# A change to a kernel

A Trainium2 kernel in raw Bass. Each change is traced through the code before it is run; then its result is given, and at the end why.

## The inputs

The reference program's inputs, by name, type and shape:

~~~text
x: float32 [128, 32, 512]
itok_B_0_23: int32 [128]
itok_B_0_7: int32 [128]
L0_cond_W: float32 [512, 512]
L0_cond_b: float32 [512]
L0_cond_lora_As: float32 [32, 512, 16]
L0_cond_lora_Bs: float32 [32, 16, 512]
L0_ffn_W_gate: float32 [1376, 512]
L0_ffn_W_up: float32 [1376, 512]
L0_ffn_W_down: float32 [512, 1376]
L1_cond_W: float32 [512, 512]
L1_cond_Wr: float32 [8, 512]
L1_cond_A: float32 [8, 16, 512]
L1_cond_B: float32 [8, 512, 16]
L1_ffn_W_base: float32 [512, 512]
L1_ffn_b_base: float32 [512]
L1_ffn_W_router: float32 [8, 512]
L1_ffn_A: float32 [8, 16, 512]
L1_ffn_B: float32 [8, 512, 16]
~~~

## The kernel

This version passes the check below. Parts that the changes do not touch are left out, as marked.

~~~python
import concourse.bass as bass
from concourse import mybir
F32 = mybir.dt.float32
F32R = mybir.dt.float32r
I32 = mybir.dt.int32
ALU = mybir.AluOpType
ACT = mybir.ActivationFunctionType
AXX = mybir.AxisListType.X
P = 128
TOK = 512
LANG_BIAS = 5.0
SCALING = 2.0
DMA = 16
def plain(ap):
    return ap.bitcast(F32)
def build(nc, x, slots, langs, w0, b0, ab_table, w_gate, w_up, w_down, wb1, rhs2, ra1, b2t, b1, out):
    NT, KC, _, _ = x.shape
    D = KC * P
    NF = w_gate.shape[0]
    NP = NF // 2
    NS = NT // 2
    n_batch = slots.shape[0] * slots.shape[1]
    SEQ = NT * TOK // n_batch
    R = 16
    GB = P // R
    GT = GB * SEQ
    NG = TOK // GT
    E = P // R
    LH = E + E * R
    TC = TOK // P
# ... lines 31 to 33 left out
    def region(nbytes):
        start = at[0]
        at[0] += (nbytes + 31) // 32 * 32
        return start
    def sb(name, shape, dt, offset):
        return nc.alloc_sbuf_tensor_at(name, [P] + list(shape), dt, offset=offset)
    W = 4
    ROW = TOK * W
    N_W = 12
    N_OP = 8
# ... lines 44 to 53 left out
    def within(start, nbytes):
        o[0], o[1] = start, start + nbytes
    def work(name, shape, dt):
        n = W
        for s in shape:
            n *= s
        h = sb(name, shape, dt, o[0])
        o[0] += (n + 31) // 32 * 32
        assert o[0] <= o[1], name
        return h
# ... lines 64 to 126 left out
    m2_hi = work("m2_hi", [KC + 1, D], F32R)
    m2_lo_at = o[0]
    m2_lo = work("m2_lo", [KC + 1, D], F32R)
    wb1_sb = sb("wb1", [KC + 1, D], F32, m2_lo_at)
    rhs2_sb = sb("rhs2", [KC, D + LH], F32, rhs2_lo_at)
    xt_hi = work("xt_hi", [KC, 2 * LH], F32R)
    xt_lo = work("xt_lo", [KC, 2 * LH], F32R)
    ra2 = work("ra2", [LH], F32)
# ... lines 135 to 168 left out
    before = work("before", [E, E], F32)
# ... lines 170 to 181 left out
    banks = [nc.alloc_psum_tensor(f"bank{i}", [P, TOK], F32) for i in range(8)]
    acc, ring = banks[:KC], banks[KC:]
    bank_a, bank_y, bank_w, bank_z = (banks[i::4] for i in range(4))
    c_dram = nc.dram_tensor("c_scratch", list(x.shape), F32, kind="Internal").ap()
    x2_dram = nc.dram_tensor("x2_scratch", list(x.shape), F32, kind="Internal").ap()
    wgu_dram = nc.dram_tensor("wgu_scratch", [NF, 8, P, 4 * P], F32, kind="Internal").ap()
    wd_dram = nc.dram_tensor("wd_scratch", [NP, 8, P, 4 * P], F32, kind="Internal").ap()
    ws_dram = nc.dram_tensor("ws_scratch", [2, P, 4 * P], F32, kind="Internal").ap()
    sem = nc.alloc_semaphore
# ... lines 191 to 218 left out
    pe_acc, pe_ring = sem("pe_acc"), sem("pe_ring")
    pe_slot = sem("pe_slot")
    ay_done, yz_done, p7s_done = sem("ay_done"), sem("yz_done"), sem("p7s_done")
    silu1_done, silu2_done = sem("silu1_done"), sem("silu2_done")
    gc21_done, gc22_done = sem("gc21_done"), sem("gc22_done")
    h1_done, h2_done = sem("h1_done"), sem("h2_done")
    day_done, dyz_done, dp7s_done, wx_done = (sem(f"{n}_done") for n in ("day", "dyz", "dp7s", "wx"))
    dp7x_done, dz22_done = sem("dp7x_done"), sem("dz22_done")
    out11_done, out12_done, out21_done, out22_done = (sem(f"out{n}_done") for n in (11, 12, 21, 22))
    x_hi, x_lo = sem("x_hi"), sem("x_lo")
    l_hi, l_lo = sem("l_hi"), sem("l_lo")
    w0_hi_done, w0_lo_done = sem("w0_hi_done"), sem("w0_lo_done")
    a_hi_done = sem("a_hi_done")
    b_hi_done, b_lo_done = sem("b_hi_done"), sem("b_lo_done")
    lh_hi_done, lh_lo_done = sem("lh_hi_done"), sem("lh_lo_done")
    c_closed, l_closed = sem("c_closed"), sem("l_closed")
    act_freed, dve_freed = sem("act_freed"), sem("dve_freed")
    fold_hi_done, fold_lo_done = sem("fold_hi_done"), sem("fold_lo_done")
    m2_eye_done, m2_hi_done, xt_hi_done = sem("m2_eye_done"), sem("m2_hi_done"), sem("xt_hi_done")
    rows_done = sem("rows_done")
    dve_chain = sem("dve_chain")
    diff_done, expo_done, picked_done = sem("diff_done"), sem("expo_done"), sem("picked_done")
    hg_done = [sem(f"hg_done{i}") for i in range(2)]
    hg1t_done, hgt_hi_done = sem("hg1t_done"), sem("hgt_hi_done")
    def nth(t, m=KC - 1):
        return t * KC + m + 1
    c_ring = [("a", 0, g, "dve") for g in range(NG)] + [("h", 0, 0, "dve")]
    c_ring += [("a", 1, g, "dve") for g in range(NG)]
    for t in range(NT):
        if 0 < t < NT - 1:
            c_ring += [("a", t + 1, g, "dve") for g in range(NG)]
        if t + 1 < NT:
            c_ring += [("h", t + 1, 0, "dve")]
    l_ring = []
    for i in range(KC + 1):
        l_ring += [("wide", i, 0, "dve"), ("slim", i, 0, "dve" if i < KC else "act")]
    l_ring += [("rx", 0, c, "act") for c in range(TC)] + [("rx", 1, c, "act") for c in range(TC)]
    l_ring += [("th", 0, 0, "dve"), ("rh", 0, 0, "dve"), ("rh", 0, 1, "dve"), ("th", 0, 1, "dve")]
    l_ring += [("th", 1, 0, "dve"), ("rh", 1, 0, "dve"), ("rh", 1, 1, "dve")]
    l_ring += [("rx", 2, c, "act") for c in range(TC)] + [("th", 1, 1, "dve")]
    for t in range(1, NT):
        if t + 1 < NT:
            l_ring += [("th", 0, t + 1, "dve"), ("rh", t + 1, 0, "dve"), ("rh", t + 1, 1, "dve")]
        if t + 2 < NT:
            l_ring += [("rx", t + 2, c, "act") for c in range(TC)]
        if t + 1 < NT:
            l_ring += [("th", 1, t + 1, "dve")]
    ring_order = c_ring + l_ring
    ring_at = {use[:3]: n for n, use in enumerate(ring_order)}
    freed_at = []
    n_freed = {"act": 0, "dve": 0}
    for use in ring_order:
        n_freed[use[3]] += 1
        freed_at.append((act_freed if use[3] == "act" else dve_freed, n_freed[use[3]]))
    ring_bank_at = [n % 4 for n in range(len(c_ring))] + [n % 4 for n in range(len(l_ring))]
    def ring_bank(*use):
        return ring[ring_bank_at[ring_at[use]]]
    def ring_full(*use):
        return ring_at[use] + 1
    def ring_freed(*use):
        return freed_at[ring_at[use]]
    hgt_turn = {use[1:3]: n + 1 for n, use in enumerate([u for u in l_ring if u[0] == "th"])}
# ... lines 281 to 287 left out
    IDENT, MASK, BEFORE, EXPERT = 3, 6, 8, 9
    W_ORDER = [1, 2, 4, 5, 6, 7, 3]
# ... lines 290 to 293 left out
    def d_due(t, m):
        n, q = len(d_steps) + 1, KC * t + m
        return range(n * q // d_points, n * (q + 1) // d_points) if q < d_points else range(0)
    def dt_stores(r):
        return len([n for n in range(len(d_steps)) if n % 4 == r])
    def pairs_of(g):
        return min(2, NP - 2 * g)
    ORDER = [1, 7, 6, 2, 5, 4, 3]
# ... lines 302 to 306 left out
    N_SLOT = len(slot_order)
    slot_at = {use: n for n, use in enumerate(slot_order)}
    N_G = 7 * NF
    LEAD = 10
    def w_moves(n):
        return n // N_W + 1
    def slot_n(s, *use):
        return N_SLOT * s + slot_at[use]
    D_ORDER = ORDER
    def op_n(s, i, p):
        return (len(D_ORDER) * s + D_ORDER.index(i)) * NP + p
    op_order = [(i, p) for i in D_ORDER for p in range(NP)]
    op_source = {1: h11, 6: h11, 2: h21, 7: h_t3, 5: h12, 4: h_t3, 3: h22}
    C_ORDER = [1, 2, 3, 7, 5, 6, 4]
    cop_source = {1: c11, 6: c11, 2: c21, 7: c_t3, 5: c12, 4: c21, 3: c22}
    def cop_n(s, q, i):
        return (2 * s + q) * 7 + C_ORDER.index(i) + 1
    cop_order = [(q, i) for q in range(2) for i in C_ORDER]
    def cop_due(t, m):
        part = {(NT - 2, 1): (0, 4), (NT - 2, 2): (4, 7), (NT - 1, 1): (7, 11), (NT - 1, 2): (11, 14)}.get((t, m), (0, 0))
        return cop_order[part[0]:part[1]]
    def l_slot(t):
        return t % 3
    def g_views(n):
        j, i = divmod(n, 7)
        i = ORDER[i]
        r = j % 2
        src = {1: wg_raw[r][:, 0:2, :], 2: wg_raw[r][:, 2:4, :], 4: wu_raw[r][:, 2:4, :],
               5: gs[r][0], 6: gs[r][1], 7: gs[r][2], 3: gs[r][3]}[i]
        hi, lo = (wring[n % N_W][:, half:half + 2 * P].rearrange("p (q c) -> p q c", q=2) for half in (0, 2 * P))
        return hi, lo, src[:, :, :]
    def d_views(n):
        if n == len(d_steps):
            src = wd_raw[n_groups % 2][:, 0, 0, :].rearrange("p (b c) -> p b c", b=2)
            return dt_[n % 4][:, :, 0, :], dt_[n % 4][:, :, 1, :], src
        g, i = d_steps[n]
        c, r = pairs_of(g), wd_raw[g % 2]
        src = {1: r[:, 0:c, 0, 0:2 * P], 2: r[:, 0:c, 1, 0:2 * P], 4: r[:, 0:c, 1, 2 * P:],
               5: ds[0][:, 0:c, :], 6: ds[1][:, 0:c, :], 7: ds[2][:, 0:c, :], 3: ds[3][:, 0:c, :]}[i]
        return dt_[n % 4][:, 0:c, 0, :], dt_[n % 4][:, 0:c, 1, :], src
    S_OF = {5: 1, 6: 2, 7: 3, 3: 4}
    fold_parts = [("wb1", i) for i in range(KC + 1)] + [("rhs2", k) for k in range(KC)]
    FOLD_BEHIND = dict(zip((20, 21, 25, 27, 28, 29, 30, 31, 33), fold_parts))
    def fold_views(which, i):
        if which == "wb1":
            return wb1_sb[:, i, :], m2_hi[:, i, :], m2_lo[:, i, :]
        return rhs2_sb[:, i, :], rhs2_hi[:, i, :], rhs2_lo[:, i, :]
    COP_BEHIND = dict(zip((11, 13, 14, 15, 16, 19, 20, 25, 27, 28, 29, 30, 31, 33), range(len(cop_order))))
    def sync_program(e):
        def load_x(t, ks=range(KC)):
            for k in ks:
                if k == 0 and t >= 2:
                    e.wait_ge(x_lo, nth(t - 2))
                e.dma_start(x_raw[t % 2][:, k, :], x[t, k]).then_inc(x_in[t % 2][k], DMA)
        def load_gate_up(j):
            if j >= 2:
                e.wait_ge(g_lo_done, 7 * (j - 1))
                e.wait_ge(gs_done, 4 * (j - 1))
            elif j == 0:
                e.wait_ge(x_lo, nth(NT - 2))
            e.dma_start(wg_raw[j % 2][:, :, :], w_gate[j]).then_inc(wg_in[j % 2], DMA)
            e.dma_start(wu_raw[j % 2][:, :, :], w_up[j]).then_inc(wu_in[j % 2], DMA)
        def store_gate_up(n):
            j, i = divmod(n, 7)
            e.wait_ge(g_lo_done, n + 1)
            e.dma_start(wgu_dram[j, ORDER[i]], plain(wring[n % N_W][:, :])).then_inc(w_moved[n % N_W], DMA)
        def load_c(s, q):
            if (s, q) != (0, 0):
                e.wait_ge(cop_lo_done, cop_n(s, q, C_ORDER[0]) - 1)
            for o_ in range(2):
                e.wait_ge(c_stored[o_], DMA * 2 * (2 * s + 2))
            e.dma_start(c11[:, :], c_dram[2 * s, q]).then_inc(cst_in[0], DMA)
            e.dma_start(c12[:, :], c_dram[2 * s + 1, q]).then_inc(cst_in[1], DMA)
            e.dma_start(c21[:, :], c_dram[2 * s, 2 + q]).then_inc(cst_in[2], DMA)
            e.dma_start(c22[:, :], c_dram[2 * s + 1, 2 + q]).then_inc(cst_in[3], DMA)
        def load_slot(n):
# ... lines 383 to 394 left out
            src = {"g": wgu_dram[a, b] if kind == "g" else None, "d": wd_dram[b, a] if kind == "d" else None,
                   "s": ws_dram[a] if kind == "s" else None}[kind]
            e.dma_start(plain(wring[n % N_W][:, :]), src).then_inc(w_moved[n % N_W], DMA)
        def load_down(g):
            if g >= 2:
                e.wait_ge(dt_lo_done, d_turn[g - 2, 3] + 1)
            if g < n_groups:
                n = pairs_of(g)
                src = w_down[4 * g * P:(4 * g + 2 * n) * P, :].rearrange("(r k p) d -> p r k d", r=n, k=2)
                e.dma_start(wd_raw[g % 2][:, 0:n, :, :], src).then_inc(wd_in[g % 2], DMA)
            else:
                e.dma_start(wd_raw[g % 2][:, 0, 0, :], w_down[2 * NP * P:NF * P, :]).then_inc(wd_in[g % 2], DMA)
        def store_down(n):
            e.wait_ge(dt_lo_done, n + 1)
            if n == len(d_steps):
                e.dma_start(ws_dram.rearrange("b p f -> p b f"),
                            plain(dt_[n % 4][:, :, :, :]).rearrange("p b h c -> p b (h c)")).then_inc(ws_stored, DMA)
                return
            g, i = d_steps[n]
            c = pairs_of(g)
            e.dma_start(wd_dram[2 * g:2 * g + c, i].rearrange("r p f -> p r f"),
                        plain(dt_[n % 4][:, 0:c, :, :]).rearrange("p r h c -> p r (h c)")).then_inc(dt_stored[n % 4], DMA)
        def extras(s, pos):
            if pos == slot_at["g", NF - 1, 1] and s + 1 < NS:
# ... lines 419 to 456 left out
        def load_unit(t):
            for n in ("c11", "c12", "c21", "c22"):
                for mp in range(2):
                    e.wait_ge(x2_stored[n, mp], DMA * (t // 2 + 1))
            if t in (1, 2):
                e.wait_ge(pe_slot, NS * N_SLOT)
            if t >= 3:
                e.wait_ge(l_closed, nth(t - 3))
                e.wait_ge(pe_acc, nth(NT + t - 3))
            for k in range(KC):
                e.dma_start(raw[l_slot(t)][:, k, :], x2_dram[t, k]).then_inc(raw_in[l_slot(t)][k], DMA)
# ... lines 468 to 509 left out
    def pool_program(e):
        def gather(t):
            for g in range(NG):
                col = NG * t + g
                if t > 0:
                    e.wait_ge(pe_ring, ring_full("a", t - 1, g))
                    e.wait_ge(b_lo_done, col - NG + 1)
                else:
                    e.wait_ge(rows_done, 1)
                e.indirect_dma_start(
                    out=ab[g][:, :], out_offset=None, in_=ab_table,
                    in_offset=bass.IndirectOffsetOnAxis(ap=row_i[:, col:col + 1], axis=0),
                ).then_inc(ab_in[g], DMA)
# ... lines 523 to 554 left out
        def t3_t1(s, p):
            n = NP * s + p
            e.wait_ge(h2_done, NF * s + 2 * p + 2)
            e.wait_ge(h1_done, NF * s + 2 * p + 2)
            if s > 0:
                e.wait_ge(op_lo_done, op_n(s - 1, 4, p) + 1)
            e.tensor_tensor(h_t3[p][:, :], h22[p][:, :], h12[p][:, :], ALU.subtract).then_inc(t3_done, 1)
            e.wait_ge(t3_done, n + 1)
            e.tensor_tensor(h12[p][:, :], h12[p][:, :], h11[p][:, :], ALU.subtract).then_inc(t1_done, 1)
        def t2(s, p):
            e.wait_ge(t1_done, NP * s + p + 1)
            e.wait_ge(op_lo_done, op_n(s, 1, p) + 1)
            e.tensor_tensor(h11[p][:, :], h22[p][:, :], h12[p][:, :], ALU.subtract).then_inc(t2_done, 1)
        def t4(s, p):
            e.wait_ge(t2_done, NP * s + p + 1)
            e.wait_ge(op_lo_done, op_n(s, 7, p) + 1)
            e.tensor_tensor(h_t3[p][:, :], h21[p][:, :], h11[p][:, :], ALU.subtract).then_inc(t4_done, 1)
# ... lines 572 to 618 left out
        e.wait_ge(ra1_in, DMA)
        e.tensor_copy(xt_hi[:, :, 0:LH], ra1_sb[:, :, :]).then_inc(pool_late_hi, 1)
        e.wait_ge(pool_late_hi, 1)
        e.tensor_tensor(xt_lo[:, :, 0:LH], ra1_sb[:, :, :], plain(xt_hi[:, :, 0:LH]),
# ... lines 623 to 625 left out
        e.wait_ge(pool_late_hi, 2)
        e.tensor_tensor(b2_lo[:, :], b2_raw[:, :], plain(b2_hi[:, :]), ALU.subtract).then_inc(pool_late, 1)
    def act_program(e):
        def split_x(t):
            for k in range(KC):
                e.wait_ge(x_in[t % 2][k], DMA * (t // 2 + 1))
                if k == 0 and t >= 2:
                    e.wait_ge(pe_acc, nth(t - 2))
                e.activation(xa_hi[t % 2][:, k, :], x_raw[t % 2][:, k, :], ACT.Copy).then_inc(x_hi, 1)
                if t == 0:
                    e.wait_ge(w0_in[k], DMA)
                    e.activation(w0_hi[:, k, :], w0_raw[:, k, :], ACT.Copy).then_inc(w0_hi_done, 1)
        def turn_a(t):
            for g in range(NG):
                e.wait_ge(pe_ring, ring_full("a", t, g))
                if t > 0:
                    e.wait_ge(pe_ring, ring_full("h", t - 1, 0))
                bank = ring_bank("a", t, g)
                e.activation(a_hi[:, g, :, :], bank[:, :].rearrange("p (k c) -> p k c", k=KC),
                             ACT.Copy).then_inc(a_hi_done, 1)
                e.wait_ge(ab_in[g], DMA * (t + 1))
                if t > 1:
                    e.wait_ge(pe_acc, nth(t - 2))
                e.activation(b_hi[t % 2][:, g, :], ab[g][:, D:2 * D], ACT.Copy).then_inc(b_hi_done, 1)
        def lora_in(t):
            e.wait_ge(dve_freed, ring_freed("h", t, 0)[1])
            if t > 1:
                e.wait_ge(pe_acc, nth(t - 2))
            e.activation(lh_hi[t % 2][:, :], h_masked[:, :], ACT.Copy).then_inc(lh_hi_done, 1)
        def close_c(t, m):
            e.wait_ge(pe_acc, nth(t, m))
            n = 2 * t + m // 2
            if n > 0:
                e.wait_ge(c_stored[m % 2], DMA * n)
            e.activation(c_out[m % 2][:, :], acc[m][:, :], ACT.Identity, bias=b0_sb[:, m:m + 1]).then_inc(c_closed, 1)
        def gate_up_hi(n):
            j, i = divmod(n, 7)
            i = ORDER[i]
            hi, _, src = g_views(n)
            if i in S_OF:
                e.wait_ge(gs_done, 4 * j + {7: 1, 5: 2, 6: 3, 3: 4}[i])
            else:
                e.wait_ge((wu_in if i == 4 else wg_in)[j % 2], DMA * (j // 2 + 1))
            if n >= N_W:
                e.wait_ge(pe_slot, n - N_W + 1)
                e.wait_ge(w_moved[n % N_W], DMA * w_moves(n - N_W))
            e.activation(hi, src, ACT.Copy).then_inc(g_hi_done, 1)
        def down_hi(n):
            hi, _, src = d_views(n)
# ... lines 675 to 682 left out
            if n >= 4:
                e.wait_ge(dt_stored[n % 4], DMA * (n // 4))
            e.activation(hi, src, ACT.Copy).then_inc(dt_hi_done, 1)
        def cop_split(s, q, i):
            n = 2 * s + q
# ... lines 688 to 695 left out
            else:
                e.wait_ge({4: c_t4_done, 5: c_t1_done, 6: c_t2_done, 7: c_t3_done}[i], n + 1)
            e.activation(cop_hi[i][:, q, :], cop_source[i][:, :], ACT.Copy).then_inc(cop_hi_done, 1)
        def op_split(s, i, p):
            n = op_n(s, i, p)
# ... lines 701 to 709 left out
            else:
                e.wait_ge({4: t4_done, 5: t1_done, 6: t2_done, 7: t3_done}[i], NP * s + p + 1)
            e.activation(op_hi[n % N_OP][:, :], op_source[i][p][:, :], ACT.Copy).then_inc(op_hi_done, 1)
        def begin_y(s, j):
            b, n = j % 2, NF * s + j
            e.wait_ge(pe_slot, slot_n(s, "g", j, 1) + 1)
            if j >= 2:
                e.wait_ge(gc21_done, n - 1)
            elif s > 0:
                e.wait_ge(out21_done, 2 * (s - 1) + b + 1)
            e.activation(bank_y[b][:, :], bank_a[b][:, :], ACT.Copy).then_inc(ay_done, 1)
        def copy_7(s, j):
            b, n = j % 2, NF * s + j
            e.wait_ge(pe_slot, slot_n(s, "g", j, 7) + 1)
            if n >= 2:
                e.wait_ge(h1_done, n - 1)
            e.activation(p7s[b][:, :], bank_w[b][:, :], ACT.Copy).then_inc(p7s_done, 1)
        def begin_z(s, j):
            b = j % 2
            e.wait_ge(pe_slot, slot_n(s, "g", j, 6) + 1)
            if j < 2 and s > 0:
                e.wait_ge(out12_done, 2 * (s - 1) + b + 1)
            e.activation(bank_z[b][:, :], bank_y[b][:, :], ACT.Copy).then_inc(yz_done, 1)
        def silu1(s, j):
            n = NF * s + j
            e.wait_ge(pe_slot, slot_n(s, "g", j, 2) + 1)
            if n >= 2:
                e.wait_ge(h1_done, n - 1)
            e.activation(s1[j % 2][:, :], bank_a[j % 2][:, :], ACT.Silu).then_inc(silu1_done, 1)
        def silu2(s, j):
            n = NF * s + j
            e.wait_ge(pe_slot, slot_n(s, "g", j, 3) + 1)
            if n >= 2:
                e.wait_ge(h2_done, n - 1)
            if s > 0 and j < 2:
                e.wait_ge(x2_stored["c12", j], DMA * s)
            e.activation(s2[j % 2][:, :], bank_z[j % 2][:, :], ACT.Silu).then_inc(silu2_done, 1)
        def h10_split(s, t):
            e.wait_ge(h1_done if t == 0 else h2_done, NF * (s + 1))
            if s > 0:
                e.wait_ge(pe_slot, slot_n(s - 1, "s", 0, 0) + 1)
            e.activation(h10_hi[t][:, :], (s1, s2)[t][0][:, :], ACT.Copy).then_inc(h10_hi_done, 1)
        def down_begin_y(s, mp):
            e.wait_ge(pe_slot, slot_n(s, "d", 1, NP - 1) + 1)
            e.wait_ge(gc21_done, NF * (s + 1))
            e.activation(bank_y[mp][:, :], bank_a[mp][:, :], ACT.Copy).then_inc(day_done, 1)
        def down_copy_7(s, mp):
            e.wait_ge(pe_slot, slot_n(s, "d", 7, NP - 1) + 1)
            e.wait_ge(h2_done, NF * (s + 1))
            e.activation(v[mp][:, :], bank_w[mp][:, :], ACT.Copy).then_inc(dp7s_done, 1)
        def down_begin_z(s, mp):
            e.wait_ge(pe_slot, slot_n(s, "d", 6, NP - 1) + 1)
            e.activation(bank_z[mp][:, :], bank_y[mp][:, :], ACT.Copy).then_inc(dyz_done, 1)
        def down_begin_w(s, mp):
            e.wait_ge(dp7x_done, 2 * s + mp + 1)
            e.wait_ge(x_second_in[mp], 2 * DMA * (s + 1))
            e.activation(bank_w[mp][:, :], s1[mp][:, :], ACT.Copy).then_inc(wx_done, 1)
        def fold_split(which, i):
            e.wait_ge(wb1_in if which == "wb1" else rhs2_in, DMA)
            first, hi, _ = fold_views(which, i)
            e.activation(hi, first, ACT.Copy).then_inc(fold_hi_done, 1)
        def weight_product(i):
            e.wait_ge(pe_ring, ring_full("slim", i, 0))
            if i < KC:
                e.wait_ge(m2_eye_done, i + 1)
            e.activation(m2_hi[:, i, :], ring_bank("wide", i, 0)[:, :], ACT.Copy).then_inc(m2_hi_done, 1)
            bank = ring_bank("slim", i, 0)
            if i < KC:
                e.activation(xt_hi[:, i, LH:2 * LH], bank[:, 0:LH], ACT.Copy).then_inc(xt_hi_done, 1)
            else:
                e.activation(ra2[:, :], bank[:, 0:LH], ACT.Copy).then_inc(act_freed, 1)
        def split_unit(t):
            s = l_slot(t)
            if t == 0:
                e.wait_ge(op_lo_done, NS * len(op_order))
            for k in range(KC):
                e.wait_ge(raw_in[s][k], DMA * (t // 3 + 1))
                if k == 0 and t >= 3:
                    e.wait_ge(pe_acc, nth(NT + t - 3))
                e.activation(act_hi[s][:, k, :], raw[s][:, k, :], ACT.Copy).then_inc(l_hi, 1)
        def route_x(t):
            for c in range(TC):
                e.wait_ge(pe_ring, ring_full("rx", t, c))
                if c == 0 and t >= 2:
                    e.wait_ge(hg_done[1], t - 1)
                e.activation(lx[t % 2][:, c, :], ring_bank("rx", t, c)[:, 0:2 * LH], ACT.Copy).then_inc(act_freed, 1)
        def router(i, t):
            e.wait_ge(diff_done, router_turn[i, t])
            if router_turn[i, t] > 1:
                e.wait_ge(picked_done, router_turn[i, t] - 1)
            e.activation(expo[:, :, :], diff[:, :, :], ACT.Exp).then_inc(expo_done, 1)
        def turn_h(i, t):
            e.wait_ge(pe_ring, ring_full("th", i, t))
            bank = ring_bank("th", i, t)
            if i == 0:
                if t > 0:
                    e.wait_ge(pe_ring, ring_full("rh", t - 1, 1))
                e.activation(hg1t[:, :], bank[:, :], ACT.Copy).then_inc(hg1t_done, 1)
                if t > 1:
                    e.wait_ge(pe_acc, nth(NT + t - 2))
            elif t > 0:
                e.wait_ge(pe_acc, nth(NT + t - 1))
            hi = hg1_hi[t % 2] if i == 0 else hg2_hi
            e.activation(hi[:, :], bank[:, :], ACT.Copy).then_inc(hgt_hi_done, 1)
        e.dma_start(slot_i[:, :], slots.unsqueeze(1).to_broadcast([GB, R, n_batch // GB])).then_inc(slots_in, DMA)
        split_x(0)
# ... lines 816 to 837 left out
        def make(s, j, k):
            if s == 0 and LEAD + 7 * j + k < N_G:
                gate_up_hi(LEAD + 7 * j + k)
# ... lines 841 to 878 left out
        def close_l(t, m):
            e.wait_ge(pe_acc, nth(NT + t, m))
            if t == 0:
                e.wait_ge(x2_stored["c11" if m < 2 else "c21", m % 2], DMA * NS)
            else:
                e.wait_ge(out_done[m], DMA * t)
            e.activation(res[m][:, :], acc[m][:, :], ACT.Identity, bias=b1_sb[:, m:m + 1]).then_inc(l_closed, 1)
# ... lines 886 to 920 left out
    def dve_program(e):
        links = [0]
        def linked(op):
            links[0] += 1
            return op.then_inc(dve_chain, 1)
# ... lines 926 to 938 left out
        def turn_a(t):
            for g in range(NG):
                e.wait_ge(a_hi_done, NG * t + g + 1)
                bank = ring_bank("a", t, g)
                e.tensor_tensor(a_lo[:, g, :, :], bank[:, :].rearrange("p (k c) -> p k c", k=KC),
                                plain(a_hi[:, g, :, :]), ALU.subtract).then_inc(dve_freed, 1)
                e.wait_ge(b_hi_done, NG * t + g + 1)
                e.tensor_tensor(b_lo[t % 2][:, g, :], ab[g][:, D:2 * D], plain(b_hi[t % 2][:, g, :]),
                                ALU.subtract).then_inc(b_lo_done, 1)
        def lora_in(t):
            e.wait_ge(pe_ring, ring_full("h", t, 0))
            if t == 0:
                e.wait_ge(pool_const, MASK)
# ... lines 952 to 954 left out
            e.scalar_tensor_tensor(
                out=h_masked[:, :].rearrange("p (g c) -> p g c", g=NG),
                in0=ring_bank("h", t, 0)[:, :].rearrange("p (g c) -> p g c", g=NG), scalar=SCALING,
                in1=own_batch[:, :].unsqueeze(1).to_broadcast([P, NG, GT]),
                op0=ALU.mult, op1=ALU.mult).then_inc(dve_freed, 1)
            e.wait_ge(lh_hi_done, t + 1)
            e.tensor_tensor(lh_lo[t % 2][:, :], h_masked[:, :], plain(lh_hi[t % 2][:, :]),
                            ALU.subtract).then_inc(lh_lo_done, 1)
        def gate_up_lo(n):
            e.wait_ge(g_hi_done, n + 1)
            hi, lo, src = g_views(n)
            e.tensor_tensor(lo, src, plain(hi), ALU.subtract).then_inc(g_lo_done, 1)
        def down_lo(n):
            e.wait_ge(dt_hi_done, n + 1)
            hi, lo, src = d_views(n)
            e.tensor_tensor(lo, src, plain(hi), ALU.subtract).then_inc(dt_lo_done, 1)
        def cop_rest(s, q, i):
            n = 2 * s + q
# ... lines 973 to 989 left out
        def op_rest(s, i, p):
            n = op_n(s, i, p)
            e.wait_ge(op_hi_done, n + 1)
            e.tensor_tensor(op_lo[n % N_OP][:, :], op_source[i][p][:, :], plain(op_hi[n % N_OP][:, :]),
                            ALU.subtract).then_inc(op_lo_done, 1)
        def h10_rest(s, t):
            e.wait_ge(h10_hi_done, 2 * s + t + 1)
            e.tensor_tensor(h10_lo[t][:, :], (s1, s2)[t][0][:, :], plain(h10_hi[t][:, :]),
                            ALU.subtract).then_inc(h10_lo_done, 1)
        def sum_c22(s, j):
            b = j % 2
            e.wait_ge(pe_slot, slot_n(s, "g", j, 5) + 1)
            e.wait_ge(p7s_done, NF * s + j + 1)
            if s > 0 and j < 2:
                e.wait_ge(x2_stored["c22", b], DMA * s)
            e.tensor_tensor(v[b][:, :], bank_z[b][:, :], p7s[b][:, :], ALU.add).then_inc(gc22_done, 1)
        def sum_c21(s, j):
            b = j % 2
            e.wait_ge(pe_slot, slot_n(s, "g", j, 4) + 1)
            e.tensor_tensor(p7s[b][:, :], bank_y[b][:, :], p7s[b][:, :], ALU.add).then_inc(gc21_done, 1)
        def product_1(s, j):
            b, n = j % 2, NF * s + j
            e.wait_ge(silu1_done, n + 1)
            e.wait_ge(gc21_done, n + 1)
            dst = s1[0] if j == NF - 1 else (h11, h21)[j % 2][j // 2]
            e.tensor_tensor(dst[:, :], s1[b][:, :], p7s[b][:, :], ALU.mult).then_inc(h1_done, 1)
        def product_2(s, j):
            b, n = j % 2, NF * s + j
            e.wait_ge(silu2_done, n + 1)
            e.wait_ge(gc22_done, n + 1)
            dst = s2[0] if j == NF - 1 else (h12, h22)[j % 2][j // 2]
            e.tensor_tensor(dst[:, :], s2[b][:, :], v[b][:, :], ALU.mult).then_inc(h2_done, 1)
        def down_7_residual(s, mp):
            e.wait_ge(pe_slot, slot_n(s, "d", 7, NP - 1) + 1)
            e.wait_ge(res_in[2 + mp], DMA * (s + 1))
            e.tensor_tensor(res[2 + mp][:, :], bank_w[mp][:, :], res[2 + mp][:, :], ALU.add).then_inc(dp7x_done, 1)
        def down_z22(s, mp):
            e.wait_ge(pe_slot, slot_n(s, "d", 5, NP - 1) + 1)
            e.wait_ge(dp7s_done, 2 * s + 2)
            e.tensor_tensor(v[mp][:, :], bank_z[mp][:, :], v[mp][:, :], ALU.add).then_inc(dz22_done, 1)
        def out21(s, mp):
            e.wait_ge(pe_slot, slot_n(s, "s", 1, 0) + 1)
            e.wait_ge(dp7x_done, 2 * s + mp + 1)
            e.tensor_tensor(res[2 + mp][:, :], bank_y[mp][:, :], res[2 + mp][:, :], ALU.add).then_inc(out21_done, 1)
        def out22(s, mp):
            e.wait_ge(pe_slot, slot_n(s, "s", 1, 0) + 1)
            e.wait_ge(dz22_done, 2 * s + mp + 1)
            e.tensor_tensor(v[mp][:, :], bank_w[mp][:, :], v[mp][:, :], ALU.add).then_inc(out22_done, 1)
        def out11(s, mp):
            e.wait_ge(pe_slot, slot_n(s, "s", 0, 0) + 1)
            e.wait_ge(res_in[mp], DMA * (s + 1))
            e.tensor_tensor(res[mp][:, :], bank_a[mp][:, :], res[mp][:, :], ALU.add).then_inc(out11_done, 1)
        def out12(s, mp):
            e.wait_ge(pe_slot, slot_n(s, "d", 3, NP - 1) + 1)
            e.wait_ge(x_second_in[mp], 2 * DMA * (s + 1))
            e.tensor_tensor(s2[mp][:, :], bank_z[mp][:, :], s2[mp][:, :], ALU.add).then_inc(out12_done, 1)
        def split_unit(t):
            s = l_slot(t)
            for k in range(KC):
                e.wait_ge(l_hi, nth(t, k))
                e.tensor_tensor(act_lo[s][:, k, :], raw[s][:, k, :], plain(act_hi[s][:, k, :]),
                                ALU.subtract).then_inc(l_lo, 1)
        def fold_rest(which, i):
            e.wait_ge(fold_hi_done, fold_parts.index((which, i)) + 1)
            first, hi, lo = fold_views(which, i)
            e.tensor_tensor(lo, first, plain(hi), ALU.subtract).then_inc(fold_lo_done, 1)
        def weight_product(i):
            if i < KC:
                e.wait_ge(pe_ring, ring_full("slim", i, 0))
                own = ring_bank("wide", i, 0)[:, i * P:(i + 1) * P]
                e.tensor_tensor(own, own, ident[:, :], ALU.add).then_inc(m2_eye_done, 1)
            e.wait_ge(m2_hi_done, i + 1)
            e.tensor_tensor(m2_lo[:, i, :], ring_bank("wide", i, 0)[:, :], plain(m2_hi[:, i, :]),
                            ALU.subtract).then_inc(dve_freed, 1)
            if i < KC:
                e.wait_ge(xt_hi_done, i + 1)
                e.tensor_tensor(xt_lo[:, i, LH:2 * LH], ring_bank("slim", i, 0)[:, 0:LH],
                                plain(xt_hi[:, i, LH:2 * LH]), ALU.subtract).then_inc(dve_freed, 1)
        def over(ap):
            return ap[:, :].unsqueeze(2).to_broadcast([P, TC, E])
        def router(i, t):
            mine = lx[t % 2][:, :, i * LH:(i + 1) * LH]
            if i == 0:
                e.wait_ge(act_freed, ring_freed("rx", t, TC - 1)[1])
            else:
                e.wait_ge(dve_freed, ring_freed("rh", t, 1)[1])
            e.wait_ge(dve_chain, links[0])
            if i == 0:
                linked(e.scalar_tensor_tensor(
                    out=logit[:, :, :], in0=lang_hot[:, TC * t:TC * t + TC, :], scalar=LANG_BIAS,
                    in1=mine[:, :, 0:E], op0=ALU.mult, op1=ALU.add))
                logits = logit[:, :, :]
                e.wait_ge(dve_chain, links[0])
            else:
                logits = mine[:, :, 0:E]
            linked(e.tensor_reduce(top[:, :], logits, AXX, ALU.max))
            e.wait_ge(dve_chain, links[0])
            if router_turn[i, t] > 1:
                e.wait_ge(expo_done, router_turn[i, t] - 1)
            e.tensor_tensor(diff[:, :, :], logits, over(top), ALU.subtract).then_inc(diff_done, 1)
            if i == 0:
                keys, weight = logits, expo[:, :, :]
            else:
                e.wait_ge(expo_done, router_turn[i, t])
                linked(e.tensor_reduce(z_sum[:, :], expo[:, :, :], AXX, ALU.add))
                e.wait_ge(dve_chain, links[0])
                linked(e.reciprocal(z_inv[:, :], z_sum[:, :]))
                e.wait_ge(dve_chain, links[0])
                linked(e.tensor_tensor(prob[:, :, :], expo[:, :, :], over(z_inv), ALU.mult))
                e.wait_ge(dve_chain, links[0])
                keys, weight = prob[:, :, :], prob[:, :, :]
            other = keys.unsqueeze(2).to_broadcast([P, TC, E, E])
            own = keys.unsqueeze(3).to_broadcast([P, TC, E, E])
            linked(e.tensor_tensor(greater[:, :, :, :], other, own, ALU.is_gt))
            linked(e.tensor_tensor(equal[:, :, :, :], other, own, ALU.is_equal))
            e.wait_ge(dve_chain, links[0])
            linked(e.tensor_tensor(equal[:, :, :, :], equal[:, :, :, :],
                                   before[:, :, :].unsqueeze(1).to_broadcast([P, TC, E, E]), ALU.mult))
            e.wait_ge(dve_chain, links[0])
            linked(e.tensor_tensor(greater[:, :, :, :], greater[:, :, :, :], equal[:, :, :, :], ALU.add))
            e.wait_ge(dve_chain, links[0])
            linked(e.tensor_reduce(rank[:, :, :], greater[:, :, :, :], AXX, ALU.add))
            e.wait_ge(dve_chain, links[0])
            e.wait_ge(expo_done, router_turn[i, t])
            e.scalar_tensor_tensor(out=picked[:, :, :], in0=rank[:, :, :], scalar=1.5, in1=weight,
                                   op0=ALU.is_lt, op1=ALU.mult).then_inc(picked_done, 1)
            e.wait_ge(picked_done, router_turn[i, t])
            linked(e.tensor_reduce(p_sum[:, :], picked[:, :, :], AXX, ALU.add))
            e.wait_ge(dve_chain, links[0])
            linked(e.reciprocal(p_inv[:, :], p_sum[:, :]))
            e.wait_ge(dve_chain, links[0])
            linked(e.scalar_tensor_tensor(out=gate[:, :, :], in0=picked[:, :, :], scalar=SCALING,
                                          in1=over(p_inv), op0=ALU.mult, op1=ALU.mult))
            e.wait_ge(dve_chain, links[0])
            if t > 0:
                e.wait_ge(pe_ring, ring_full("th", i, t - 1))
            e.tensor_tensor(
                hg[i][:, :, :, :], mine[:, :, E:LH].rearrange("p c (e r) -> p c e r", e=E),
                gate[:, :, :].unsqueeze(3).to_broadcast([P, TC, E, R]), ALU.mult).then_inc(hg_done[i], 1)
            e.wait_ge(hg_done[i], t + 1)
        def turn_h(i, t):
            e.wait_ge(hgt_hi_done, hgt_turn[i, t])
            hi, lo = (hg1_hi[t % 2], hg1_lo[t % 2]) if i == 0 else (hg2_hi, hg2_lo)
            e.tensor_tensor(lo[:, :], ring_bank("th", i, t)[:, :], plain(hi[:, :]),
                            ALU.subtract).then_inc(dve_freed, 1)
        def route_h(t):
            for half in range(2):
                e.wait_ge(pe_ring, ring_full("rh", t, half))
                part = lx[t % 2][:, 2 * half:2 * half + 2, LH:2 * LH]
                e.tensor_tensor(part, part, ring_bank("rh", t, half)[:, 0:2 * LH].rearrange("p (c n) -> p c n", c=2),
                                ALU.add).then_inc(dve_freed, 1)
        e.memset(plain(warm[:, :]), 0.0).then_inc(warm_done, 1)
        e.wait_ge(pool_const, 1)
        linked(e.tensor_single_scalar(r_i[:, :], part_i[:, :], R - 1, ALU.bitwise_and))
# ... lines 1144 to 1172 left out
        def make(s, j, ks):
            for k in ks:
                if s == 0 and LEAD + 7 * j + k < N_G:
                    gate_up_lo(LEAD + 7 * j + k)
# ... lines 1177 to 1241 left out
    def pe_program(e):
        def mm(out_ap, lhs, rhs, start, stop):
            return e.matmul(out_ap, lhs, rhs, start=start, stop=stop, skip_group_check=True)
        def mm3(out_ap, w_hi, w_lo, v_hi, v_lo, start, stop):
            mm(out_ap, w_hi, v_hi, start, False)
            mm(out_ap, w_hi, v_lo, False, False)
            return mm(out_ap, w_lo, v_hi, False, stop)
        def take_ring(*use):
            n = ring_at[use]
            first = len(c_ring)
            if n in range(first, first + 4):
                last_of_f = (out11_done, out21_done, out22_done, out12_done)[n - first]
                e.wait_ge(last_of_f, 2 * NS)
            elif n >= 4:
                e.wait_ge(*freed_at[n - 4])
            return ring_bank(*use)
        def turn_a(t):
            for g in range(NG):
                e.wait_ge(ab_in[g], DMA * (t + 1))
                if t == 0:
                    e.wait_ge(pool_const, IDENT)
                bank = take_ring("a", t, g)
                for k in range(KC):
                    done = e.transpose(bank[:, k * P:(k + 1) * P], ab[g][:, k * P:(k + 1) * P], ident[:, :])
                done.then_inc(pe_ring, 1)
        def lora_in(t):
            s = t % 2
            bank = take_ring("h", t, 0)
            for g in range(NG):
                e.wait_ge(*ring_freed("a", t, g))
                for k in range(KC):
                    if g == 0:
                        e.wait_ge(x_lo, nth(t, k))
                    tok = slice(g * GT, (g + 1) * GT)
                    done = mm3(bank[:, tok], a_hi[:, g, k, :], a_lo[:, g, k, :],
                               xa_hi[s][:, k, tok], xa_lo[s][:, k, tok], k == 0, k == KC - 1)
            done.then_inc(pe_ring, 1)
        def cond_base(t, m, k):
            mm3(acc[m][:, :], w0_hi[:, k, m * P:(m + 1) * P], w0_lo[:, k, m * P:(m + 1) * P],
                xa_hi[t % 2][:, k, :], xa_lo[t % 2][:, k, :], k == 0, False)
        def cond_lora(t, m):
            s = t % 2
            for g in range(NG):
                tok = slice(g * GT, (g + 1) * GT)
                done = mm3(acc[m][:, tok], b_hi[s][:, g, m * P:(m + 1) * P], b_lo[s][:, g, m * P:(m + 1) * P],
                           lh_hi[s][:, tok], lh_lo[s][:, tok], False, g == NG - 1)
            done.then_inc(pe_acc, 1)
        def take_slot(n):
            if n < N_G:
                e.wait_ge(g_lo_done, n + 1)
            else:
                e.wait_ge(w_moved[n % N_W], DMA * w_moves(n))
            return wring[n % N_W]
        BANK_OF = {1: bank_a, 2: bank_a, 7: bank_w, 6: bank_y, 4: bank_y, 5: bank_z, 3: bank_z}
        def gate_up(s, j, i):
# ... lines 1297 to 1300 left out
            if s == 0 and j == 1 and i == 1:
                e.wait_ge(*ring_freed("h", NT - 1, 0))
            if i == 1 and j >= 2:
                e.wait_ge(silu1_done, n - 1)
# ... lines 1305 to 1345 left out
            wt = take_slot(slot_n(s, "s", half, 0))
            e.wait_ge(h10_lo_done, 2 * s + 2)
            if half == 1:
                e.wait_ge(wx_done, 2 * s + 2)
            else:
                e.wait_ge(dz22_done, 2 * s + 2)
            for mp in range(2):
                w_hi, w_lo = wt[:, mp * P:(mp + 1) * P], wt[:, (2 + mp) * P:(3 + mp) * P]
                first, second = (bank_a, bank_z) if half == 0 else (bank_y, bank_w)
                mm3(first[mp][:, :], w_hi, w_lo, h10_hi[0][:, :], h10_lo[0][:, :], False, True)
                done = mm3(second[mp][:, :], w_hi, w_lo, h10_hi[1][:, :], h10_lo[1][:, :], False, True)
            done.then_inc(pe_slot, 1)
        def weight_product(i):
            if i == 0:
                e.wait_ge(fold_lo_done, len(fold_parts))
            wide, slim = take_ring("wide", i, 0), take_ring("slim", i, 0)
            for out_ap, cols in ((wide[:, :], slice(0, D)), (slim[:, 0:LH], slice(D, D + LH))):
                for k in range(KC):
                    part = slice(k * P, (k + 1) * P)
                    done = mm3(out_ap, m2_hi[:, i, part], m2_lo[:, i, part],
                               rhs2_hi[:, k, cols], rhs2_lo[:, k, cols], k == 0, k == KC - 1)
                done.then_inc(pe_ring, 1)
        def route_x(t):
            v = l_slot(t)
            e.wait_ge(l_lo, nth(t))
            if t == 0:
                e.wait_ge(pool_late, 1)
                e.wait_ge(*ring_freed("wide", KC, 0))
                e.wait_ge(*ring_freed("slim", KC - 1, 0))
            for c in range(TC):
                bank = take_ring("rx", t, c)
                tok = slice(c * P, (c + 1) * P)
                for k in range(KC):
                    done = mm3(bank[:, 0:2 * LH], act_hi[v][:, k, tok], act_lo[v][:, k, tok],
                               xt_hi[:, k, :], xt_lo[:, k, :], k == 0, k == KC - 1)
                done.then_inc(pe_ring, 1)
        def turn_h(i, t):
            bank = take_ring("th", i, t)
            e.wait_ge(hg_done[i], t + 1)
            flat = hg[i][:, :, :, :].rearrange("p c e r -> p c (e r)")
            for c in range(TC):
                done = e.transpose(bank[:, c * P:(c + 1) * P], flat[:, c, :], ident[:, :])
            done.then_inc(pe_ring, 1)
        def route_h(t):
            e.wait_ge(hg1t_done, t + 1)
            if t == 0:
                e.wait_ge(*ring_freed("slim", KC, 0))
            for half in range(2):
                bank = take_ring("rh", t, half)
                for c2 in range(2):
                    c = 2 * half + c2
                    done = mm(bank[:, c2 * LH:(c2 + 1) * LH], hg1t[:, c * P:(c + 1) * P], ra2[:, :], True, True)
                done.then_inc(pe_ring, 1)
        def out_base(t, m):
            v = l_slot(t)
            if t == 0:
                e.wait_ge((out11_done, out21_done, out22_done, out12_done)[m], 2 * NS)
            else:
                e.wait_ge(l_closed, nth(t - 1, m))
            if m == 0:
                e.wait_ge(l_lo, nth(t))
            cols = slice(m * P, (m + 1) * P)
            for k in range(KC):
                mm3(acc[m][:, :], m2_hi[:, k, cols], m2_lo[:, k, cols],
                    act_hi[v][:, k, :], act_lo[v][:, k, :], k == 0, False)
            if m == 0:
                e.wait_ge(*ring_freed("th", 0, t))
            mm3(acc[m][:, :], m2_hi[:, KC, cols], m2_lo[:, KC, cols],
                hg1_hi[t % 2][:, :], hg1_lo[t % 2][:, :], False, False)
        def out_close(t, m):
            if m == 0:
                e.wait_ge(*ring_freed("th", 1, t))
            cols = slice(m * P, (m + 1) * P)
            mm3(acc[m][:, :], b2_hi[:, cols], b2_lo[:, cols], hg2_hi[:, :], hg2_lo[:, :],
                False, True).then_inc(pe_acc, 1)
        e.wait_ge(warm_done, 1)
        for _ in range(9):
# ... lines 1423 to 1490 left out
        def _(e):
            sync_program(e)
        @block.gpsimd
        def _(e):
            pool_program(e)
        @block.scalar
        def _(e):
            act_program(e)
        @block.vector
        def _(e):
            dve_program(e)
        @block.tensor
        def _(e):
            pe_program(e)
def kernel(x, itok_B_0_23, itok_B_0_7, L0_cond_W, L0_cond_b, L0_cond_lora_As, L0_cond_lora_Bs,
# ... lines 1506 to 1510 left out
    def chunked(w):
        w = np.asarray(w)
        return w.reshape(-1, P, w.shape[1]).transpose(1, 0, 2)
    def padded(w):
        w = np.asarray(w)
        return np.concatenate([w, np.zeros((-w.shape[0] % P, w.shape[1]), w.dtype)])
    def by_chunk(w):
        return w.reshape(-1, P, w.shape[1] // P, P).transpose(0, 3, 2, 1)
    def by_part(w):
        return w.reshape(w.shape[0] // P, P, -1, P).transpose(1, 2, 0, 3).reshape(P, w.shape[1] // P, -1)
    x = np.asarray(x)
    B, S, D = x.shape
# ... lines 1523 to 1545 left out
    args = {k: nc.dram_tensor(f"in_{k}", v.shape, mybir.dt.from_np(v.dtype), kind="ExternalInput").ap()
            for k, v in arrays.items()}
    out = nc.dram_tensor("out", (n_tiles, D // P, P, TOK), F32, kind="ExternalOutput").ap()
# ... lines 1549 to 1553 left out
~~~

## The check

Each version is built for the chip and then run in the instruction-level simulator with its race detector on. The run must end, and the outputs must be finite and agree with the reference within bounds. A version can fail by a data race, a semaphore race, a deadlock, NaN or inf, wrong values, a read of memory that it has not written, or a refusal by the build. The simulator fills memory that was never written with NaN and refuses most reads of bytes that still belong to an earlier tile.

## Change 1, to the kernel above

~~~diff
--- before.py
+++ after.py
@@ -234,7 +234,7 @@
     c_closed, l_closed = sem("c_closed"), sem("l_closed")
     act_freed, dve_freed = sem("act_freed"), sem("dve_freed")
     fold_hi_done, fold_lo_done = sem("fold_hi_done"), sem("fold_lo_done")
-    m2_eye_done, m2_hi_done, xt_hi_done = sem("m2_eye_done"), sem("m2_hi_done"), sem("xt_hi_done")
+    m2_eye_done, m2_hi_done, xt_hi_done, xt_lo_done = (sem(f"{n}_done") for n in ("m2_eye", "m2_hi", "xt_hi", "xt_lo"))
     rows_done = sem("rows_done")
     dve_chain = sem("dve_chain")
     diff_done, expo_done, picked_done = sem("diff_done"), sem("expo_done"), sem("picked_done")
@@ -251,7 +251,7 @@
             c_ring += [("h", t + 1, 0, "dve")]
     l_ring = []
     for i in range(KC + 1):
-        l_ring += [("wide", i, 0, "dve"), ("slim", i, 0, "dve" if i < KC else "act")]
+        l_ring += [("wide", i, 0, "dve"), ("slim", i, 0, "dve")]
     l_ring += [("rx", 0, c, "act") for c in range(TC)] + [("rx", 1, c, "act") for c in range(TC)]
     l_ring += [("th", 0, 0, "dve"), ("rh", 0, 0, "dve"), ("rh", 0, 1, "dve"), ("th", 0, 1, "dve")]
     l_ring += [("th", 1, 0, "dve"), ("rh", 1, 0, "dve"), ("rh", 1, 1, "dve")]
@@ -345,6 +345,7 @@
                5: ds[0][:, 0:c, :], 6: ds[1][:, 0:c, :], 7: ds[2][:, 0:c, :], 3: ds[3][:, 0:c, :]}[i]
         return dt_[n % 4][:, 0:c, 0, :], dt_[n % 4][:, 0:c, 1, :], src
     S_OF = {5: 1, 6: 2, 7: 3, 3: 4}
+    CUT = 3 * P
     fold_parts = [("wb1", i) for i in range(KC + 1)] + [("rhs2", k) for k in range(KC)]
     FOLD_BEHIND = dict(zip((20, 21, 25, 27, 28, 29, 30, 31, 33), fold_parts))
     def fold_views(which, i):
@@ -770,14 +771,13 @@
             e.activation(hi, first, ACT.Copy).then_inc(fold_hi_done, 1)
         def weight_product(i):
             e.wait_ge(pe_ring, ring_full("slim", i, 0))
+            left, right = ring_bank("wide", i, 0), ring_bank("slim", i, 0)
+            own = xt_hi[:, i, LH:2 * LH] if i < KC else ra2[:, :]
+            e.activation(own, right[:, D - CUT:D - CUT + LH], ACT.Copy).then_inc(xt_hi_done, 1)
             if i < KC:
                 e.wait_ge(m2_eye_done, i + 1)
-            e.activation(m2_hi[:, i, :], ring_bank("wide", i, 0)[:, :], ACT.Copy).then_inc(m2_hi_done, 1)
-            bank = ring_bank("slim", i, 0)
-            if i < KC:
-                e.activation(xt_hi[:, i, LH:2 * LH], bank[:, 0:LH], ACT.Copy).then_inc(xt_hi_done, 1)
-            else:
-                e.activation(ra2[:, :], bank[:, 0:LH], ACT.Copy).then_inc(act_freed, 1)
+            e.activation(m2_hi[:, i, 0:CUT], left[:, 0:CUT], ACT.Copy).then_inc(m2_hi_done, 1)
+            e.activation(m2_hi[:, i, CUT:D], right[:, 0:D - CUT], ACT.Copy).then_inc(m2_hi_done, 1)
         def split_unit(t):
             s = l_slot(t)
             if t == 0:
@@ -1055,16 +1055,21 @@
             e.tensor_tensor(lo, first, plain(hi), ALU.subtract).then_inc(fold_lo_done, 1)
         def weight_product(i):
             if i < KC:
-                e.wait_ge(pe_ring, ring_full("slim", i, 0))
-                own = ring_bank("wide", i, 0)[:, i * P:(i + 1) * P]
+                side, at_col = ("wide", i * P) if (i + 1) * P <= CUT else ("slim", i * P - CUT)
+                e.wait_ge(pe_ring, ring_full(side, i, 0))
+                own = ring_bank(side, i, 0)[:, at_col:at_col + P]
                 e.tensor_tensor(own, own, ident[:, :], ALU.add).then_inc(m2_eye_done, 1)
-            e.wait_ge(m2_hi_done, i + 1)
-            e.tensor_tensor(m2_lo[:, i, :], ring_bank("wide", i, 0)[:, :], plain(m2_hi[:, i, :]),
+            left, right = ring_bank("wide", i, 0), ring_bank("slim", i, 0)
+            e.wait_ge(xt_hi_done, i + 1)
+            if i < KC:
+                e.tensor_tensor(xt_lo[:, i, LH:2 * LH], right[:, D - CUT:D - CUT + LH],
+                                plain(xt_hi[:, i, LH:2 * LH]), ALU.subtract).then_inc(xt_lo_done, 1)
+            e.wait_ge(m2_hi_done, 2 * i + 1)
+            e.tensor_tensor(m2_lo[:, i, 0:CUT], left[:, 0:CUT], plain(m2_hi[:, i, 0:CUT]),
                             ALU.subtract).then_inc(dve_freed, 1)
-            if i < KC:
-                e.wait_ge(xt_hi_done, i + 1)
-                e.tensor_tensor(xt_lo[:, i, LH:2 * LH], ring_bank("slim", i, 0)[:, 0:LH],
-                                plain(xt_hi[:, i, LH:2 * LH]), ALU.subtract).then_inc(dve_freed, 1)
+            e.wait_ge(m2_hi_done, 2 * i + 2)
+            e.tensor_tensor(m2_lo[:, i, CUT:D], right[:, 0:D - CUT], plain(m2_hi[:, i, CUT:D]),
+                            ALU.subtract).then_inc(dve_freed, 1)
         def over(ap):
             return ap[:, :].unsqueeze(2).to_broadcast([P, TC, E])
         def router(i, t):
@@ -1359,7 +1364,7 @@
             if i == 0:
                 e.wait_ge(fold_lo_done, len(fold_parts))
             wide, slim = take_ring("wide", i, 0), take_ring("slim", i, 0)
-            for out_ap, cols in ((wide[:, :], slice(0, D)), (slim[:, 0:LH], slice(D, D + LH))):
+            for out_ap, cols in ((wide[:, 0:CUT], slice(0, CUT)), (slim[:, 0:D - CUT + LH], slice(CUT, D + LH))):
                 for k in range(KC):
                     part = slice(k * P, (k + 1) * P)
                     done = mm3(out_ap, m2_hi[:, i, part], m2_lo[:, i, part],
@@ -1370,8 +1375,7 @@
             e.wait_ge(l_lo, nth(t))
             if t == 0:
                 e.wait_ge(pool_late, 1)
-                e.wait_ge(*ring_freed("wide", KC, 0))
-                e.wait_ge(*ring_freed("slim", KC - 1, 0))
+                e.wait_ge(xt_lo_done, KC)
             for c in range(TC):
                 bank = take_ring("rx", t, c)
                 tok = slice(c * P, (c + 1) * P)
@@ -1404,6 +1408,8 @@
                 e.wait_ge(l_closed, nth(t - 1, m))
             if m == 0:
                 e.wait_ge(l_lo, nth(t))
+            if t == 0 and m == 0:
+                e.wait_ge(*ring_freed("slim", KC, 0))
             cols = slice(m * P, (m + 1) * P)
             for k in range(KC):
                 mm3(acc[m][:, :], m2_hi[:, k, cols], m2_lo[:, k, cols],
~~~

### Trace

1. Hunks in order.
 - Semaphores: `xt_lo_done` is added.
 - `l_ring`: the last slim use, ("slim", KC), is now freed by "dve" instead of "act".
 - `CUT = 3 * P`.
 - ACT `weight_product`: it copies `xt_hi`/`ra2` from slim first, then copies `m2_hi` in two parts, from wide and from slim.
 - DVE `weight_product`: the identity add may land in slim, `xt_lo` moves forward, and `m2_lo` is written in two parts.
 - PE `weight_product`: wide gets 384 columns and slim gets the rest.
 - PE `route_x`: two ring waits are replaced by `xt_lo_done` at KC.
 - PE `out_base`: at t=0, m=0 a wait on the freeing of slim KC is added.

2. Shapes. `acc, ring = banks[:KC], banks[KC:]` together with four ring slots gives KC=4 and D=512. E=8 and R=16 give LH=136. Wide is `[:, 0:384]` with rhs columns 0:384. Slim is `[:, 0:264]` with rhs columns 384:648, and `rhs2_sb` is D+LH=648 wide. 264 fp32 is 1056 bytes, inside a 2 KiB bank. In slim, columns 0:128 hold m2 columns 384:512, and 128:264 hold the LoRA part. ACT reads `right[:, D - CUT:D - CUT + LH]`, which is 128:264, and DVE reads the same for `xt_lo`. The values match the old layout.

3. Ring counts. The first ten `l_ring` uses are wide 0, slim 0, up to wide 4, slim 4, all "dve". DVE increments `dve_freed` after the left `m2_lo` and again after the right one, for i=0..4: ten increments in table order. ACT no longer increments `act_freed` here, and the table no longer counts one for it, so the first rx release is the first act entry. The counts agree.

4. Do the releases cover ACT's reads? Wide i is released after `m2_hi_done` reached 2i+1, which is the left copy. Slim i is released after 2i+2, and `xt_hi_done` i+1 was awaited before that. For i=4 the values are 9, 10 and 5; ACT produces ten `m2_hi_done` and five `xt_hi_done` increments. Each of these semaphores is incremented by one engine only, so no foreign increment can meet a wait early.

5. Could an in-place write to m2 reach PE's operands too soon? ACT waits `ring_full("slim", i, 0)` before any write for i, and PE increments that after its last matmul reading `m2_hi[:, i, part]`. The tensor page of the Trainium skill says matmuls complete in program order. DVE's `m2_lo` writes follow ACT's copies. Row i+1 is separate. This is clean.

6. The identity add for i=0: side is wide, columns 0:128, waiting only for wide full. PE may still be writing slim 0, but that is the next ring bank. i=1 and i=2 use wide columns 128:256 and 256:384, likewise. For i=3, `(i + 1) * P` is 512, above 384, so `side, at_col` is ("slim", 0): the add reads and writes slim columns 0:128 after `ring_full("slim", 3, 0)`. `m2_lo` reads the added values only after `m2_eye_done`, ACT's copy and `m2_hi_done`, so the DVE read-after-write is closed. One operand is PSUM and the other is the SBUF `ident`, which is legal.

7. What does ACT do at i=3 in the meantime? Its order is `e.wait_ge(pe_ring, ring_full("slim", i, 0))`, then `e.activation(own, right[:, ...])` with `xt_hi_done`, and only then `e.wait_ge(m2_eye_done, i + 1)`. So ACT's read of slim 3, columns 128:264, is released by the same PE increment as DVE's read-modify-write of slim 3, columns 0:128. Is there another edge? From ACT to DVE: `e.wait_ge(xt_hi_done, i + 1)` stands after the add. From DVE to ACT: `m2_eye_done` is awaited after the copy. Previous-trip edges (`m2_hi_done` 5 and 6, `m2_eye_done` 3) order neither of the two. Nothing orders them.

8. The bytes are disjoint, but both instructions cover all 128 partitions of one bank. The Trainium skill's PSUM page says hardware does not arbitrate when ScalarE and VectorE touch the same bank and quadrant, even at disjoint columns. It reports PSUM_COLLISION, wrong reads and mostly dropped colliding writes, though a write colliding only with a read landed intact. In the old code the add was in wide and ACT waited for it before reading wide, while the slim read came later, so no DVE write to PSUM lay beside an ACT access of its bank.

9. Is read against read also new? `xt_lo` on slim can overlap ACT's right copy of `m2_hi`. Printed lines of the passing kernel hold a similar pair: `down_copy_7` and `down_7_residual` both read `bank_w[mp]` after the same slot, with no visible edge. That suggests the check lets two reads share a bank. It does not cover step 7, where one side writes. Whether the detector works per bank or per byte for this pair decides the result; the check's list names bank conflicts.

10. `route_x(0)`: `xt_lo_done` at 4 implies `xt_hi_done` 4, and `pool_late` remains for columns 0:LH. The banks: rx 0..3 at t=0 are ring uses 10..13, so `take_ring` waits for uses 6..9 (wide 3, slim 3, wide 4, slim 4). The rx products therefore cannot overwrite a bank still being read. PE can begin rx 0 while m2 row 4 is split, and it does not read m2.

11. `out_base(0, 0)` reads columns 0:128 of every row of `m2_hi` and `m2_lo`. The added wait on slim KC is the tenth `dve_freed` entry of this ring, after both parts of every row, which closes that. `route_h(0)` uses `ra2`; its wait on slim KC now goes through DVE, which had awaited `xt_hi_done` 5. No wait cycle appears: the wait ahead of ACT's first copy is on PE alone, so is the wait ahead of the add, and the rest follows in order. `gate_up`, `load_slot` and the omitted call order are partly unseen and are not changed.

12. Weighing. Counts, layout and operand lifetimes hold. The one fault is at i=3: DVE's identity add writes the slim bank with no order against ACT's `xt_hi` copy from the same bank. It is unordered on every schedule and is the first thing likely to be met. A byte-only detector would let it pass. The forecast is a PSUM bank conflict, reported as a data race.

Verdict before the run: it fails with a data race (chance of passing: 27 in 100).

### Result

The version failed with a data race.

~~~text
PsumBankConflict: PSUM bank conflict (core 0): Activation READ(bank5) and the earlier DVE READ(bank5) both use PSUM bank 5, partitions 0-31, and nothing orders them: the earlier instruction is DVE instruction #665 and engine Activation is only synchronized with DVE instructions through #664.
Prior Instruction I-6043 : DVE TensorTensor wait:S[xt_hi_done]>=1 out=[dt.float32r@xt_lo_192_set+136:[[1088, 128], [1, 136]]] in=[dt.float32@bank5_set+128:[[512, 128], [1, 136]], dt.float32@xt_hi_191_set+136:[[1088, 128], [1, 136]]] op=AluOpType.subtract  update:S[xt_lo_done]++1
Current Instruction I-4131 : ACT Activation out=[dt.float32r@m2_hi_187_set+384:[[2560, 128], [1, 128]]] in=[dt.float32@bank5_set:[[512, 128], [1, 128]], 0, 1, 0] func=ActivationFunctionType.Copy  update:S[m2_hi_done]++1
~~~

## Trying a fix

Both instructions in the message are reads of bank5, which is slim 0 (`ring[1]`). DVE's `xt_lo` subtract, waiting for `xt_hi_done` 1, reads columns 128:264. ACT's right copy into `m2_hi` at +384 reads columns 0:128. ACT is synchronized through DVE instruction #664, likely the identity add behind `m2_eye_done`, and the subtract is #665. Step 9 saw this pair but took reads as allowed; the change split m2 into slim and moved `xt_lo` forward. The right copy needs a wait for `xt_lo_done` at i + 1; this keeps `xt_lo` early for `route_x`, which moving the subtract behind the copy would delay. Step 7's pair is the same slip on slim 3: the add must wait for `xt_hi_done` when its side is slim.

~~~diff
--- before.py
+++ after.py
@@ -778,4 +778,6 @@
                 e.wait_ge(m2_eye_done, i + 1)
             e.activation(m2_hi[:, i, 0:CUT], left[:, 0:CUT], ACT.Copy).then_inc(m2_hi_done, 1)
+            if i < KC:
+                e.wait_ge(xt_lo_done, i + 1)
             e.activation(m2_hi[:, i, CUT:D], right[:, 0:D - CUT], ACT.Copy).then_inc(m2_hi_done, 1)
         def split_unit(t):
@@ -1058,4 +1060,6 @@
                 side, at_col = ("wide", i * P) if (i + 1) * P <= CUT else ("slim", i * P - CUT)
                 e.wait_ge(pe_ring, ring_full(side, i, 0))
+                if side == "slim":
+                    e.wait_ge(xt_hi_done, i + 1)
                 own = ring_bank(side, i, 0)[:, at_col:at_col + P]
                 e.tensor_tensor(own, own, ident[:, :], ALU.add).then_inc(m2_eye_done, 1)
~~~

On each slim bank the order becomes ACT's `xt_hi` copy, the add if any, `xt_lo`, ACT's right copy, DVE's right `m2_lo`. Wide is ordered by `m2_eye_done` and `m2_hi_done`. No increment is added, so the counts stand. No cycle forms: `xt_hi` needs only PE, `xt_lo` needs `xt_hi`, and the right copy needs `xt_lo`. Row 4 has no `xt_lo` and skips its wait. The remaining risk is a fault in left-out call order exposed by the earlier `route_x`. Chance of passing: 88 in 100.

The patched version passed the check.

The run confirms that the check passes with both waits; it was not run on a chip. The patch cures the reported pair and gives up the overlap of ACT's right copy with DVE's `xt_lo`. Moving the subtract behind `m2_hi_done` at 2 * i + 2 would also order the pair. No run tested the slim-side wait alone. "`xt_hi` needs only PE" is false from row 1 on: it also queues behind ACT's row-0 waits.

## Why change 1 failed

The rule comes from the message: two engines on one PSUM bank and the same partitions need an order, even for two reads of disjoint columns.

In the passing kernel the `xt_hi` copy was ACT's last read of `slim`, so the same `xt_hi_done` wait protected `xt_lo`.

The result on a chip could be wrong: the Trainium skill's PSUM page reports PSUM_COLLISION and mostly wrong data for ScalarE and VectorE reads overlapping on one bank and quadrant. Not run there.

The trace in hindsight. The forecast was right, but its chosen cause was not the reported one. Step 9 found the very pair, `xt_lo` against ACT's right copy, then dropped it: "suggests the check lets two reads share a bank" is false, since the message rejects READ against READ. That inference rested on `down_copy_7` and `down_7_residual`, whose call order is left out. Step 12's "The one fault is at i=3" is false: the read pair stands at i=0 to 3 and was met at i=0, so step 12's "the first thing likely to be met" is false too. Step 9's "the check's list names bank conflicts" is also false: the printed list names a data race but no bank conflict. Step 7's pair at i=3 is unordered in the printed code, though no run reported it; the patched version closes it with `xt_hi_done` before the add. The result settles the doubt whether disjoint columns count.

To carry over. When columns are moved into a PSUM bank that more than one engine uses, list every access of that bank by each engine and check that every two accesses by different engines in the same 32-partition quadrant are ordered by completion waits, directly or through a chain, with reads against reads included.
